# A change to a kernel

A Trainium2 kernel in raw Bass. Each change is traced through the code before it is run; then its result is given, and at the end why.

## The inputs

The reference program's inputs, by name, type and shape:

~~~text
x: float32 [32, 112, 512]
ctx_512: float32 [32, 375, 128]
L0_xattn_Wq: float32 [512, 512]
L0_xattn_Wkv_expand: float32 [1024, 128]
L0_xattn_Wout: float32 [512, 512]
L0_ffn_gate_w: float32 [8, 512]
L0_ffn_expert_fc1: float32 [8, 352, 512]
L0_ffn_expert_fc2: float32 [8, 352, 512]
L0_ffn_expert_proj: float32 [8, 512, 352]
L0_ffn_shared_fc1: float32 [1408, 512]
L0_ffn_shared_fc2: float32 [1408, 512]
L0_ffn_shared_proj: float32 [512, 1408]
L0_ffn_shared_gate_w: float32 [1, 512]
~~~

## The kernel

This version passes the check below. Parts that the changes do not touch are left out, as marked.

~~~python
from contextlib import ExitStack
import numpy as np
import concourse.bass as bass
from concourse import mybir
F32 = mybir.dt.float32
F32R = mybir.dt.float32r
I32 = mybir.dt.int32
ALU = mybir.AluOpType
ACT = mybir.ActivationFunctionType
AX = mybir.AxisListType
P = 128
SEQ = 112
C = 512
KC = C // P
HEADS = 16
HD = C // HEADS
LAT = 128
EXPERTS = 8
TB = 4
PEELED = 4
GT = TB * SEQ
HT = GT // 2
ST = 512
SB = ST // P
JOB = 256
JT = JOB // P
FE = 352
F_CHUNKS = [(0, 128), (128, 128), (256, 96)]
FS = 1408
SC = FS // P
EPS = 1e-5
MASKED = -3.0e38
SCALE = HD ** -0.5
def at_least(eng, sem, count):
    if isinstance(count, int) and count <= 0:
        return
    eng.wait_ge(sem, count)
TURNS = [((-1, stage, k), 0, bank) for stage, k, bank in
# ... lines 39 to 47 left out
class Turns:
    def __init__(self, batches):
        self.batches = batches
    def there(self, g, j, lag):
        if not isinstance(g, int):
            return True
        if j < 0:
            return g == 0
        return 0 <= g * TB + j - lag < self.batches
    def of(self, g, b):
        return [key for key, lag, bank in TURNS if bank == b and self.there(g, key[0], lag)]
    def nth(self, g, j, stage, part=0):
        if stage not in ("x0", "q0", "k0") and j < 0:
            g, j = g - 1, j + TB
        b = self.bank(stage, part)
        if isinstance(g, int):
            return sum(len(self.of(i, b)) for i in range(g)) + self.of(g, b).index((j, stage, part)) + 1
        all_of = [key for key, _, bank in TURNS if bank == b and key[0] >= 0]
        return sum(len(self.of(i, b)) for i in range(PEELED)) + (g - PEELED) * len(all_of) + all_of.index((j, stage, part)) + 1
    def bank(self, stage, part=0):
        return next(bank for key, _, bank in TURNS if key[1:] == (stage, part))
def build_program(nc, x, ctxT, wq, wkv, wout, gates, w_experts, w_shared, out):
    NB = x.shape[0]
    NG = NB // TB
    NTOK = NB * SEQ
    NJOBS = (2 * NTOK + EXPERTS * (JOB - 1)) // JOB
    LIST = -(-NTOK // JOB) * JOB
    CHUNKS = LIST // JOB
    SLOTS = (EXPERTS - 1) * LIST + (NJOBS - EXPERTS + 1) * JOB
    SLOTS = max(SLOTS, EXPERTS * LIST)
    NS = NTOK // ST
    assert NB % TB == 0 and NG >= 6 and SLOTS % P == 0 and NTOK % ST == 0 and NS >= 4
    WJ = 2 * KC * FE + 3 * C
    WS = (2 * KC + 4) * P
    ctx = ExitStack()
    with ctx:
        def sem(name):
            return ctx.enter_context(nc.semaphore(name))
        def keep(name, shape, dt=F32):
            return ctx.enter_context(nc.sbuf_tensor(name, shape, dt))
        x1_dram = nc.dram_tensor("x1_dram", [NTOK, C], F32).ap()
        normed_dram = nc.dram_tensor("normed_dram", [NTOK, C], F32).ap()
        normedT_dram = nc.dram_tensor("normedT_dram", [P, KC, NTOK], F32).ap()
        lists_dram = nc.dram_tensor("lists_dram", [SLOTS, 1], I32).ap()
        expert_out_dram = nc.dram_tensor("expert_out_dram", [NJOBS * JOB, C], F32).ap()
        route_dram = nc.dram_tensor("route_dram", [NTOK, 7], F32).ap()
        psum = ctx.enter_context(nc.psum_tensor("psum", [P, 8, 512], F32))
        def bank(b, rows=P, cols=512):
            return psum[0:rows, b, 0:cols]
        ident = keep("ident", [P, P])
        jobs_i = keep("jobs_i", [1, 2 * NJOBS], I32)
        prefer = keep("prefer", [P, TB, EXPERTS])
        moved = keep("moved", [P, SB, EXPERTS])
        wj_raw = keep("wj_raw", [P, WJ])
        phase_a = ExitStack()
        def sa(name, shape, dt=F32):
            return phase_a.enter_context(nc.sbuf_tensor(name, shape, dt))
        wq_hi, wq_lo = sa("wq_hi", [P, KC, C], F32R), sa("wq_lo", [P, KC, C], F32R)
        wkv_hi, wkv_lo = sa("wkv_hi", [P, 2 * C], F32R), sa("wkv_lo", [P, 2 * C], F32R)
        wout_hi, wout_lo = sa("wout_hi", [P, KC, C], F32R), sa("wout_lo", [P, KC, C], F32R)
        gates_sb = sa("gates_sb", [P, KC, EXPERTS + 1])
        ident_r = sa("ident_r", [SEQ, SEQ], F32R)
        mask_f = sa("mask_f", [SEQ, TB * SEQ])
        mask_r = sa("mask_r", [SEQ, TB * SEQ], F32R)
        before_f = sa("before_f", [SEQ, SEQ])
        ones_f = sa("ones_f", [SEQ, P])
        neg_half = sa("neg_half", [SEQ, 1])
        list_at = sa("list_at", [P, TB, EXPERTS])
        token_id = sa("token_id", [SEQ, TB], I32)
        zero_ids = sa("zero_ids", [P, SLOTS // P], I32)
        x_in = sa("x_in", [SEQ, TB, C])
        x_res = sa("x_res", [SEQ, 2, C])
        xn1 = sa("xn1", [SEQ, TB, C])
        stat1, stat2 = sa("stat1", [SEQ, 6]), sa("stat2", [SEQ, 6])
        mv1, mv2 = sa("mv1", [SEQ, 2, 2]), sa("mv2", [SEQ, 2, 2])
        rs1, rs2 = sa("rs1", [SEQ, 2, 2]), sa("rs2", [SEQ, 2, 2])
        xT_hi, xT_lo = sa("xT_hi", [P, KC, GT], F32R), sa("xT_lo", [P, KC, GT], F32R)
        ctx_in = sa("ctx_in", [LAT, GT])
        ctx_hi, ctx_lo = sa("ctx_hi", [LAT, GT], F32R), sa("ctx_lo", [LAT, GT], F32R)
        qT, kT = sa("qT", [P, KC, GT]), sa("kT", [P, KC, GT])
        v_sb = sa("v_sb", [SEQ, 2, C])
        smax = sa("smax", [SEQ, 4, 4])
        minus_max = sa("minus_max", [SEQ, 4, 4])
        probs = sa("probs", [SEQ, 2, HEADS, SEQ])
        probsT = sa("probsT", [SEQ, HEADS, SEQ])
        rsum = sa("rsum", [SEQ, 2, HEADS])
        rinv = sa("rinv", [SEQ, HEADS])
        rinv_wide = sa("rinv_wide", [SEQ, HEADS, HD])
        rinvT = sa("rinvT", [P, KC * SEQ])
        attnT = sa("attnT", [P, KC * SEQ])
        aT_hi, aT_lo = sa("aT_hi", [P, 2, KC, SEQ], F32R), sa("aT_lo", [P, 2, KC, SEQ], F32R)
        x1 = sa("x1", [SEQ, 2, C])
        xn2 = sa("xn2", [SEQ, 2, C])
# ... lines 141 to 149 left out
        chosen = sa("chosen", [SEQ, TB + 1, EXPERTS])
        jb = {n: sa("jb_" + n, [P, EXPERTS]) for n in ("total", "n", "end", "begin", "rows")}
        job_no = sa("job_no", [1, NJOBS, EXPERTS])
        job_w = sa("job_w", [1, NJOBS, EXPERTS])
# ... lines 154 to 157 left out
        def sc(name, shape, dt=F32):
            return phase_c.enter_context(nc.sbuf_tensor(name, shape, dt))
# ... lines 160 to 171 left out
        def sb(name, shape, dt=F32):
            return phase_b.enter_context(nc.sbuf_tensor(name, shape, dt))
        base = sb("base", [P, SB, C])
        ws_rest = [sb(n, [P, SC - 1, WS], F32R) for n in ("ws_hi", "ws_lo")]
        silu_s = sb("silu_s", [P, ST])
# ... lines 177 to 196 left out
        S = {n: sem(n) for n in names}
# ... lines 198 to 208 left out
        CN = ("wc_hi_made wc_split hc_hi_made hc_split gT_hi_made "
# ... lines 210 to 213 left out
        BN = ("ws_hi_made ws_split nT_loaded nT_hi_made nT_split hs_hi_made "
# ... lines 215 to 222 left out
        JOB_TURNS = {"h1": (4, 6, 4), "h2": (5, 7, 5), "xT": (6, 7, 4, 5)}
        JOB_NTH = {("h1", 0): 1, ("h1", 2): 2, ("xT", 2): 3, ("h2", 0): 1, ("h2", 2): 2, ("xT", 3): 3,
                   ("h1", 1): 1, ("xT", 0): 2, ("h2", 1): 1, ("xT", 1): 2}
        JOB_USES = {4: 3, 5: 3, 6: 2, 7: 2}
        def nth_c(n, stage, i):
            b = JOB_TURNS[stage][i]
            if stage == "xT":
                n = n - 1
                if isinstance(n, int) and n < 0:
                    return 1
            return 1 + n * JOB_USES[b] + JOB_NTH[stage, i]
        def jobs(eng, body):
            pairs = (NJOBS - 2 - 3) // 2
            for n in range(3):
                body(n, n % 2)
            with eng.Fori(0, pairs) as i:
                body(2 * i + 3, 1)
                body(2 * i + 4, 0)
            for n in range(3 + 2 * pairs, NJOBS):
                body(n, n % 2)
        def last_job(n):
            return isinstance(n, int) and n == NJOBS - 1
        def is_job(n):
            return not isinstance(n, int) or n < NJOBS
        def times(k, n, p):
            return (k // 2) * (n - p) + k
        W_PARTS = [slice(0, 2 * KC * FE), slice(2 * KC * FE, WJ)]
        def nth_b(g, i):
            return g * (6 if i % 2 == 0 else 5) + i // 2 + 1
        def wait_h_c(eng, n, i):
            eng.wait_ge(emptied_c[JOB_TURNS["h2"][i]], nth_c(n, "h2", i))
        def wait_h_s(eng, g, i):
            eng.wait_ge(emptied_b[5 + 2 * (i % 2)], nth_b(g, i))
        def shared_groups(eng, body):
            body(0)
            body(1)
            with eng.Fori(2, NS - 1) as g:
                body(g)
            body(NS - 1)
        HALVES = ((0, 1), (2, 3))
        turns = Turns(NB)
        nth, there = turns.nth, turns.there
        WEIGHTS = [(wkv, wkv_raw[:, :], wkv_hi[:, :], wkv_lo[:, :])]
# ... lines 266 to 269 left out
        SPLITS = [(0, *WEIGHTS[0][1:])]
# ... lines 271 to 274 left out
        def wait_filled(eng, g, j, stage, part=0):
            eng.wait_ge(filled[turns.bank(stage, part)], nth(g, j, stage, part))
        def wait_emptied(eng, g, j, stage, part=0):
            eng.wait_ge(emptied[turns.bank(stage, part)], nth(g, j, stage, part))
        def groups(eng, body, peeled):
            for g in range(PEELED):
                body(g)
            with eng.Fori(PEELED, NG - peeled) as g:
                body(g)
            for g in range(NG - peeled, NG + 2):
                body(g)
        def is_last(n):
            return isinstance(n, int) and n == NG
        def route_of(n):
            return route_last if is_last(n) else route
        def slots_of(n):
            return slots_last if is_last(n) else slots_i
        def routes(g):
            return not isinstance(g, int) or g >= 2
        def settled(eng):
            eng.sem_inc(S["waits_over"], 1)
        def is_first(g):
            return isinstance(g, int) and g == 0
        def half_of(j):
            return (HT, GT) if j < 2 else (0, HT)
        def halves_split(g, j):
            return 2 * g + (2 if j < 2 else 3)
        def front_ready(eng, g, j, stage, m):
            if j == 0 and is_first(g):
                wait_emptied(eng, 0, -1, stage + "0", m // 2)
            else:
                wait_emptied(eng, g, j - 2 + m // 2, stage)
        def before(g, n):
            return not isinstance(g, int) or g < n
# ... lines 309 to 316 left out
        def _(sp):
# ... lines 318 to 372 left out
            def load_group(g):
                if not is_first(g):
                    sp.wait_ge(S["nT_split"], KC * g)
                sp.dma_start(nT_in[:, :, :], normedT_groups[bass.ds(g, 1)].rearrange("a p k n -> (a p) k n")).then_inc(S["nT_loaded"], 16)
            def load_ids(n, p):
                if not (isinstance(n, int) and n < 2):
                    sp.wait_ge(gathered[p], times(16 * JT, n - 2, p))
                settled(sp)
                row = sp.value_load(jobs_i[0:1, bass.ds(n + NJOBS, 1)], min_val=0, max_val=SLOTS // JOB - 1)
                sp.dma_start(job_ids[p][:, :], lists_of[bass.ds(row, 1)].rearrange("a p j -> (a p) j")).then_inc(ids_loaded[p], 16)
            def load_weights(n, p):
                if not (isinstance(n, int) and n < 2):
                    sp.wait_ge(S["wc_split"], 2 * (n - 1))
                settled(sp)
                expert = sp.value_load(jobs_i[0:1, bass.ds(n, 1)], min_val=0, max_val=EXPERTS - 1)
                sp.dma_start(wj_raws[p][:, :], w_experts[bass.ds(expert, 1)].rearrange("a p n -> (a p) n")).then_inc(wjraw_loaded[p], 16)
# ... lines 389 to 392 left out
            def job_body(n, p):
                if is_job(n + 2):
                    load_ids(n + 2, p)
                    load_weights(n + 2, p)
                if last_job(n):
                    sp.wait_ge(S["wc_split"], 2 * NJOBS)
                    for i in range(2):
                        sp.dma_start(wj_raw[:, i * WS:(i + 1) * WS], w_shared[i]).then_inc(ws_loaded[i], 16)
                    load_group(0)
                sp.wait_ge(S["y_emptied"], JT * (n + 1))
                sp.dma_start(rows_of[bass.ds(n, 1)].rearrange("a p n -> (a p) n"),
                             y_c[:, :, :].rearrange("p j c -> p (j c)")).then_inc(S["y_stored"], 16)
# ... lines 405 to 409 left out
            def load_base(g):
                if not is_first(g):
                    sp.wait_ge(S["shared_added"], SB * g)
                    sp.dma_start(out_rows[bass.ds(g - 1, 1)].rearrange("a p b c -> (a p) b c"), base[:, :, :]).then_inc(S["out_stored"], 16)
                    sp.wait_ge(S["out_stored"], 16 * g)
                sp.dma_start(base[:, :, :], x1_groups[bass.ds(g, 1)].rearrange("a p b c -> (a p) b c")).then_inc(S["base_loaded"], 16)
                sp.dma_start(route_b[:, :, :], route_groups[bass.ds(g, 1)].rearrange("a p b f -> (a p) b f")).then_inc(S["route_b_loaded"], 16)
            for i in range(2, SC):
# ... lines 418 to 424 left out
            sp.wait_ge(S["shared_added"], SB * NS)
            sp.dma_start(out_rows[NS - 1], base[:, :, :]).then_inc(S["out_stored"], 16)
            sp.wait_ge(S["out_stored"], 16 * NS)
        @block.tensor
        def _(pe):
            def product(out_ap, pairs):
                n, last = 0, 3 * len(pairs) - 1
                for (ah, al), (bh, bl) in pairs:
                    for u, v in ((ah, bh), (ah, bl), (al, bh)):
                        mm = pe.matmul(out_ap, u, v, start=(n == 0), stop=(n == last))
                        n += 1
                return mm
            def take(g, j, stage, part=0):
                count = nth(g, j, stage, part) - 1
                b = turns.bank(stage, part)
                at_least(pe, emptied[b], count)
                return b
            def rows_across(b, j):
                for k in range(KC):
                    mm = pe.transpose(psum[:, b, k * SEQ:(k + 1) * SEQ], xn1[:, j, k * P:(k + 1) * P], ident[0:SEQ, 0:SEQ])
                mm.then_inc(filled[b], 1)
            def keys(b, ms, at, to):
                for i, m in enumerate(ms):
                    cols = slice(m * P, (m + 1) * P)
                    mm = product(psum[:, b, i * HT:(i + 1) * HT], [((wkv_hi[:, cols], wkv_lo[:, cols]), (ctx_hi[:, at:to], ctx_lo[:, at:to]))])
                mm.then_inc(filled[b], 1)
            def queries(b, ms, at, to):
                for i, m in enumerate(ms):
                    cols = slice(m * P, (m + 1) * P)
                    mm = product(psum[:, b, i * HT:(i + 1) * HT], [((wq_hi[:, k, cols], wq_lo[:, k, cols]), (xT_hi[:, k, at:to], xT_lo[:, k, at:to]))
                                                                   for k in range(KC)])
                mm.then_inc(filled[b], 1)
            def first_front():
                for j in range(2):
                    pe.wait_ge(S["xn1_ready"], j + 1)
                    rows_across(take(0, -1, "x0", j), j)
                pe.wait_ge(S["w_split"], 1)
                pe.wait_ge(S["ctx_split"], 1)
                for i in range(2):
                    keys(take(0, -1, "k0", i), HALVES[i], 0, HT)
                for j in range(2):
                    wait_emptied(pe, 0, -1, "x0", j)
                for i in range(2):
                    pe.wait_ge(S["w_split"], 2 + i)
                    queries(take(0, -1, "q0", i), HALVES[i], 0, HT)
                for j in range(2, 4):
                    pe.wait_ge(S["xn1_ready"], j + 1)
                    rows_across(take(0, -1, "x0", j), j)
            def next_front(g, j):
                at, to = half_of(j)
                if there(g, j, -2):
                    if j == 0 and is_first(g):
                        for i in (2, 3):
                            wait_emptied(pe, 0, -1, "x0", i)
                    elif j % 2 == 0:
                        wait_emptied(pe, g, j - 1, "xT")
                    queries(take(g, j, "q"), HALVES[j % 2], at, to)
                    pe.wait_ge(S["ctx_split"], halves_split(g, j))
                    keys(take(g, j, "k"), HALVES[j % 2], at, to)
                if there(g, j, -TB):
                    pe.wait_ge(S["xn1_ready"], g * TB + j + TB + 1)
                    rows_across(take(g, j, "xT"), j)
            def step(g, j):
                t = g * TB + j
                tok = slice(j * SEQ, (j + 1) * SEQ)
                if there(g, j, 0):
                    b = take(g, j, "value")
                    product(bank(b, SEQ), [((ctx_hi[:, tok], ctx_lo[:, tok]), (wkv_hi[:, C:2 * C], wkv_lo[:, C:2 * C]))]).then_inc(filled[b], 1)
                if there(g, j, 0):
                    for i in range(2):
                        if not (is_first(g) and j == 0):
                            pe.wait_ge(S["exp_done"], 2 * (t - 1) + i + 1)
                        elif i == 0:
                            pe.wait_ge(S["consts_copied"], 2)
                        for r in HALVES[i]:
                            pe.matmul(bank(r, SEQ, TB * SEQ), ident_r[:, :], mask_r[:, :], start=True, stop=False)
                    for m in range(KC):
                        if j % 2 == 0 and m % 2 == 0:
                            front_ready(pe, g, j, "q", m)
                            front_ready(pe, g, j, "k", m)
                        for r in range(4):
                            rows = slice(r * HD, (r + 1) * HD)
                            mm = pe.matmul(psum[0:SEQ, r, m * SEQ:(m + 1) * SEQ], qT[rows, m, tok], kT[rows, m, tok],
                                           start=False, stop=(m == KC - 1))
                    mm.then_inc(S["scores_done"], 1)
                if there(g, j, 1):
                    pe.wait_ge(S["exp_done"], 2 * t)
                    for i in range(4):
                        b = take(g, j, "probsT", i)
                        for r in range(4):
                            mm = pe.transpose(psum[0:SEQ, b, r * SEQ:(r + 1) * SEQ],
                                              probs[:, (j + 1) % 2, 4 * r + i, :], ident[0:SEQ, 0:SEQ])
                        mm.then_inc(filled[b], 1)
                if there(g, j, 1):
                    pe.wait_ge(S["rinv_spread"], t)
                    b = take(g, j, "sumT")
                    for m in range(KC):
                        mm = pe.transpose(psum[:, b, m * SEQ:(m + 1) * SEQ], rinv_wide[:, 4 * m:4 * m + 4, :].rearrange("s h d -> s (h d)"),
                                          ident[0:SEQ, 0:SEQ])
                    mm.then_inc(filled[b], 1)
                if there(g, j, 1):
                    wait_emptied(pe, g, j - 1, "value")
                    b = take(g, j, "outT")
                    for m in range(KC):
                        wait_emptied(pe, g, j, "probsT", m)
                        for r in range(4):
                            h = 4 * m + r
                            mm = pe.matmul(psum[r * HD:(r + 1) * HD, b, m * SEQ:(m + 1) * SEQ], v_sb[:, (j + 1) % 2, h * HD:(h + 1) * HD],
                                           probsT[:, h, :], start=True, stop=True)
                    mm.then_inc(filled[b], 1)
                def normT():
                    if there(g, j, 3):
                        pe.wait_ge(S["xn2_ready"], t - 2)
                        b = take(g, j, "normT")
                        for k in range(KC):
                            mm = pe.transpose(psum[:, b, k * SEQ:(k + 1) * SEQ], xn2[:, (j + 1) % 2, k * P:(k + 1) * P], ident[0:SEQ, 0:SEQ])
                        mm.then_inc(filled[b], 1)
                def proj():
                    if there(g, j, 2):
                        if is_first(g):
                            pe.wait_ge(S["w_split"], 4)
                        pe.wait_ge(S["attnT_split"], t - 1)
                        b = take(g, j, "proj")
                        product(bank(b, SEQ), [((aT_hi[:, j % 2, k, :], aT_lo[:, j % 2, k, :]), (wout_hi[:, k, :], wout_lo[:, k, :]))
                                               for k in range(KC)]).then_inc(filled[b], 1)
# ... lines 550 to 560 left out
                if j == 2 and routes(g):
                    pe.wait_ge(S["choice_ready"], g - 1)
                    b = take(g, j, "rank")
                    pe.matmul(bank(b, SEQ, TB * EXPERTS), before_f[:, :], rt["pick"][:, :, :].rearrange("p b e -> p (b e)"), start=True, stop=False)
                    pe.matmul(bank(b, SEQ, TB * EXPERTS), ones_f[:, 0:SEQ], chosen[:, 0:TB, :].rearrange("p b e -> p (b e)"),
                              start=False, stop=True).then_inc(filled[b], 1)
                next_front(g, j)
            def body(g):
                if is_first(g):
                    first_front()
                for j in range(TB):
                    step(g, j)
            pe.wait_ge(S["consts_made"], 8)
            groups(pe, body, 1)
            pe.wait_ge(S["exp_done"], 2 * NB)
            pe.wait_ge(S["choice_ready"], NG)
            pe.matmul(bank(0, P, EXPERTS), ones_f[:, :], chosen[:, TB, :], start=True, stop=True).then_inc(S["table_step"], 1)
            pe.wait_ge(S["table_ready"], 1)
            pe.sem_inc(S["phase_a_done"], 1)
            def take_c(n, stage, i):
                b = JOB_TURNS[stage][i]
                at_least(pe, emptied_c[b], nth_c(n, stage, i) - 1)
                return b
            def tokens(n, p, ks):
                for k in ks:
                    if k == 0:
                        pe.wait_ge(gathered[p], times(16 * JT, n, p))
                    b = take_c(n, "xT", k)
                    for j in range(JT):
                        mm = pe.transpose(psum[:, b, j * P:(j + 1) * P], xg[p][:, j, k * P:(k + 1) * P], ident[:, :])
                    mm.then_inc(filled_c[b], 1)
            def hidden(n, p, i):
                at, rows = F_CHUNKS[i]
                for c, stage in enumerate(("h1", "h2")):
                    b = take_c(n, stage, i)
                    pairs = []
                    for k in range(KC):
                        cols = slice(c * KC * FE + k * FE + at, c * KC * FE + k * FE + at + rows)
                        pairs.append(((wj_hi[p][:, cols], wj_lo[p][:, cols]), (gT_hi[:, k, :], gT_lo[:, k, :])))
                    product(bank(b, rows, JOB), pairs).then_inc(filled_c[b], 1)
            def project(n, p, i):
                rows = F_CHUNKS[i][1]
                pe.wait_ge(S["hc_split"], 3 * n + i + 1)
                if i == 0:
                    pe.wait_ge(S["wc_split"], 2 * (n + 1))
                    at_least(pe, S["y_emptied"], JT * n)
                cols = slice(2 * KC * FE + i * C, 2 * KC * FE + (i + 1) * C)
                w_hi, w_lo = wj_hi[p][0:rows, cols], wj_lo[p][0:rows, cols]
                for j in range(JT):
                    tok = slice(j * P, (j + 1) * P)
                    a_hi, a_lo = hc_hi[0:rows, i, tok], hc_lo[0:rows, i, tok]
                    for q, (u, v) in enumerate(((a_hi, w_hi), (a_hi, w_lo), (a_lo, w_hi))):
                        mm = pe.matmul(bank(j), u, v, start=(i == 0 and q == 0), stop=(i == 2 and q == 2))
# ... lines 614 to 645 left out
            def project_s(g, i):
# ... lines 647 to 653 left out
                for j in range(SB):
                    tok = slice(j * P, (j + 1) * P)
                    a_hi, a_lo = hs_hi[:, i % 2, tok], hs_lo[:, i % 2, tok]
                    for q, (u, v) in enumerate(((a_hi, w_hi), (a_hi, w_lo), (a_lo, w_hi))):
                        mm = pe.matmul(bank(j), u, v, start=(i == 0 and q == 0), stop=(i == SC - 1 and q == 2))
                mm.then_inc(S["proj_s_done"], 1)
            def shared_body(g):
                hidden_s(g, 0)
                for i in range(1, SC):
                    hidden_s(g, i)
                    project_s(g, i - 1)
                project_s(g, SC - 1)
            shared_groups(pe, shared_body)
        @block.scalar
        def _(act):
            def weights_hi(n):
                raw, hi, _ = SPLITS[n][1:]
                act.wait_ge(w_loaded[SPLITS[n][0]], 16)
                act.activation(hi, raw, ACT.Copy).then_inc(S["w_hi_made"], 1)
            def x_hi(g, j, stage, part, b):
                wait_filled(act, g, j, stage, part)
                seq = part if stage == "x0" else j
                act.activation(xT_hi[:, :, seq * SEQ:(seq + 1) * SEQ], bank(b, P, GT).rearrange("p (k s) -> p k s", k=KC),
                               ACT.Copy).then_inc(S["xT_hi_made"], 1)
            def evacuate(g, j, stage, part, dst, ms, at, to):
                b = turns.bank(stage, part)
                wait_filled(act, g, j, stage, part)
                act.activation(dst[:, ms[0]:ms[1] + 1, at:to], bank(b, P, GT).rearrange("p (m s) -> p m s", m=2),
                               ACT.Copy).then_inc(emptied[b], 1)
            def first_front():
                weights_hi(0)
                for j in range(2):
                    x_hi(0, -1, "x0", j, turns.bank("x0", j))
                weights_hi(1)
                weights_hi(2)
                for i in range(2):
                    evacuate(0, -1, "k0", i, kT, HALVES[i], 0, HT)
                for i in range(2):
                    evacuate(0, -1, "q0", i, qT, HALVES[i], 0, HT)
                for j in range(2, 4):
                    x_hi(0, -1, "x0", j, turns.bank("x0", j))
                weights_hi(3)
            def body(g):
                if is_first(g):
                    first_front()
                for j in range(TB):
                    t = g * TB + j
                    def rinv_to_rows():
                        b = turns.bank("sumT")
                        if there(g, j, 2):
                            wait_emptied(act, g, j - 1, "outT")
                        wait_filled(act, g, j, "sumT")
                        act.activation(rinvT[:, :], bank(b, P, GT), ACT.Copy).then_inc(emptied[b], 1)
# ... lines 707 to 717 left out
                    if there(g, j, 0):
                        at_least(act, S["rinv_made"], t - 1)
                        for i in range(2):
                            act.wait_ge(S["max_made"], 2 * t + i + 1)
                            for r in HALVES[i]:
                                for m in range(KC):
                                    done = act.activation(probs[:, j % 2, 4 * r + m, :], psum[0:SEQ, r, m * SEQ:(m + 1) * SEQ], ACT.Exp,
                                                          bias=minus_max[:, r, m:m + 1], scale=SCALE,
                                                          accum_out=rsum[:, j % 2, 4 * m + r:4 * m + r + 1])
# ... lines 727 to 746 left out
            def tokens_hi(n, ks):
                for k in ks:
                    if k == 0 and not (isinstance(n, int) and n == 0):
                        act.wait_ge(filled_c[5], nth_c(n - 1, "h2", 2))
                    b = JOB_TURNS["xT"][k]
                    act.wait_ge(filled_c[b], nth_c(n, "xT", k))
                    act.activation(gT_hi[:, k, :], bank(b, P, JOB), ACT.Copy).then_inc(S["gT_hi_made"], 1)
            def silu_c_of(n, i):
                rows = F_CHUNKS[i][1]
                b = JOB_TURNS["h1"][i]
                if not (isinstance(n, int) and n == 0):
                    wait_h_c(act, n - 1, i)
                act.wait_ge(filled_c[b], nth_c(n, "h1", i))
                act.activation(silu_c[0:rows, i, :], bank(b, rows, JOB), ACT.Silu).then_inc(emptied_c[b], 1)
            def h_hi_of(n, i):
                rows = F_CHUNKS[i][1]
                if not (isinstance(n, int) and n == 0):
                    act.wait_ge(S["y_filled"], n)
                wait_h_c(act, n, i)
                act.activation(hc_hi[0:rows, i, :], h_c[0:rows, i, :], ACT.Copy).then_inc(S["hc_hi_made"], 1)
            def split_ws_hi(i):
                act.wait_ge(ws_loaded[i % 2], 16 * (i // 2 + 1))
                act.activation(ws_hi[i], wj_raw[:, (i % 2) * WS:(i % 2 + 1) * WS], ACT.Copy).then_inc(S["ws_hi_made"], 1)
            def split_nT_hi(g):
                for k in range(KC):
                    if k == 0:
                        if not is_first(g):
                            act.wait_ge(filled_b[5], nth_b(g - 1, SC - 1))
                        act.wait_ge(S["nT_loaded"], 16 * (g + 1))
                    act.activation(nT_hi[:, k, :], nT_in[:, k, :], ACT.Copy).then_inc(S["nT_hi_made"], 1)
# ... lines 777 to 809 left out
                    act.wait_ge(filled_b[b], nth_b(g, i))
                    act.activation(silu_s[:, :], bank(b), ACT.Silu).then_inc(emptied_b[b], 1)
                    at_least(act, S["proj_s_done"], SC * g + i - 1)
                    wait_h_s(act, g, i)
                    act.activation(hs_hi[:, i % 2, :], h_s[:, :], ACT.Copy).then_inc(S["hs_hi_made"], 1)
                if not (isinstance(g, int) and g == NS - 1):
                    split_nT_hi(g + 1)
            act.wait_ge(S["phase_c_done"], 4)
            shared_groups(act, shared_body)
        @block.gpsimd
        def _(pool):
            pool.memset(ident[:, :], 0.0).then_inc(S["pow_step"], 1)
            pool.memset(mask_f[:, :], 0.0).then_inc(S["pow_step"], 1)
            pool.memset(before_f[:, :], 1.0).then_inc(S["pow_step"], 1)
            pool.memset(neg_half[:, :], -0.5).then_inc(S["consts_made"], 1)
            pool.memset(ones_f[:, :], 1.0).then_inc(S["consts_made"], 1)
            pool.memset(zero_ids[:, :], 0).then_inc(S["consts_made"], 1)
            pool.iota(token_id[:, :], pattern=[[SEQ, TB]], base=0, channel_multiplier=1).then_inc(S["consts_made"], 1)
            pool.iota(token_last[:, :], pattern=[[SEQ, TB]], base=(NG - 1) * GT, channel_multiplier=1).then_inc(S["consts_made"], 1)
            pool.wait_ge(S["pow_step"], 3)
            pool.affine_select(out=ident[:, :], in_=ident[:, :], compare_op=ALU.not_equal, fill=1.0, base=0,
                               pattern=[[-1, P]], channel_multiplier=1).then_inc(S["consts_made"], 1)
            pool.affine_select(out=mask_f[:, :], in_=mask_f[:, :], compare_op=ALU.is_ge, fill=MASKED, base=0,
                               pattern=[[0, TB], [-1, SEQ]], channel_multiplier=1).then_inc(S["consts_made"], 1)
            pool.affine_select(out=before_f[:, :], in_=before_f[:, :], compare_op=ALU.is_gt, fill=0.0, base=0,
                               pattern=[[1, SEQ]], channel_multiplier=-1).then_inc(S["consts_made"], 1)
            pool.wait_ge(S["consts_made"], 8)
            pool.dma_start(lists_dram.rearrange("(p n) a -> p (n a)", p=P), zero_ids[:, :]).then_inc(S["lists_zeroed"], 16)
            def inverse_root(mv, rs, slot, stats_sem, made_sem, n):
                at_least(pool, S[made_sem], 2 * n - 2)
                pool.wait_ge(S[stats_sem], n)
                settled(pool)
                pool.tensor_scalar(rs[:, slot, 0:1], mv[:, slot, 1:2], EPS, 1.0, ALU.add, ALU.mult).then_inc(S[made_sem], 1)
                pool.wait_ge(S[made_sem], 2 * n - 1)
                pool.tensor_tensor(rs[:, slot, 1:2], rs[:, slot, 0:1], neg_half[:, :], ALU.pow).then_inc(S[made_sem], 1)
            def split_context(n, g, half):
                at, to = half * HT, (half + 1) * HT
                if not is_first(g):
                    wait_filled(pool, g - 1, 2 * half + 1, "value")
                pool.wait_ge(S["ctx_loaded"], 16 * (g + 1))
                settled(pool)
                pool.tensor_scalar(ctx_hi[:, at:to], ctx_in[:, at:to], 1.0, 0.0, ALU.mult, ALU.add).then_inc(S["ctx_hi_made"], 1)
                pool.wait_ge(S["ctx_hi_made"], n)
                pool.tensor_tensor(ctx_lo[:, at:to], ctx_in[:, at:to], ctx_hi[:, at:to].bitcast(F32), ALU.subtract).then_inc(S["ctx_split"], 1)
            def scatter(n, items):
                pool.wait_ge(S["slots_ready"], n)
                settled(pool)
                for c, b in items:
                    pool.indirect_dma_start(out=lists_dram, out_offset=bass.IndirectOffsetOnAxis(ap=slots_of(n)[:, c, b:b + 1], axis=0),
                                            in_=(token_last if is_last(n) else token_id)[:, b:b + 1], in_offset=None).then_inc(S["lists_stored"], 16)
            ITEMS = [(c, b) for c in range(2) for b in range(TB)]
            def move_ids(n):
                pool.wait_ge(S["lists_stored"], 16 * 2 * TB * n)
                settled(pool)
                pool.tensor_scalar(token_id[:, :], token_id[:, :], float(GT), 1.0, ALU.add, ALU.mult).then_inc(S["ids_moved"], 1)
                pool.wait_ge(S["ids_moved"], n)
# ... lines 866 to 870 left out
            def body(g):
                for j in range(TB):
                    t = g * TB + j
                    if there(g, j, 1):
                        if there(g, j, 2):
                            wait_filled(pool, g, j - 1, "sumT")
                        pool.wait_ge(S["rinv_made"], t)
                        settled(pool)
                        pool.tensor_copy(rinv_wide[:, :, :], rinv[:, :].unsqueeze(2).to_broadcast([SEQ, HEADS, HD])).then_inc(S["rinv_spread"], 1)
                    if there(g, j, 3):
                        inverse_root(mv2, rs2, (j + 1) % 2, "stats2", "rstd2_made", t - 2)
# ... lines 882 to 909 left out
            def split_hi(n, p):
                pool.wait_ge(wjraw_loaded[p], times(16, n, p))
                if not (isinstance(n, int) and n < 2):
                    pool.wait_ge(S["y_filled"], n - 1)
                if isinstance(n, int) and n == 1:
                    pool.wait_ge(S["wc_hi_made"], 2)
                settled(pool)
                for part in W_PARTS:
                    pool.tensor_scalar(wj_hi[p][:, part], wj_raws[p][:, part], 1.0, 0.0, ALU.mult, ALU.add).then_inc(S["wc_hi_made"], 1)
            def gather(n, p):
                if not (isinstance(n, int) and n < 2):
                    for k in range(KC):
                        b = JOB_TURNS["xT"][k]
                        pool.wait_ge(filled_c[b], nth_c(n - 2, "xT", k))
                pool.wait_ge(ids_loaded[p], times(16, n, p))
                settled(pool)
                for j in range(JT):
                    pool.indirect_dma_start(out=xg[p][:, j, :], out_offset=None, in_=normed_dram,
                                            in_offset=bass.IndirectOffsetOnAxis(ap=job_ids[p][:, j:j + 1], axis=0)).then_inc(gathered[p], 16)
            gather(0, 0)
            gather(1, 1)
            def job_body(n, p):
                if not last_job(n):
                    split_hi(n + 1, 1 - p)
                if is_job(n + 2):
                    gather(n + 2, p)
# ... lines 936 to 940 left out
            pool.wait_ge(S["y_stored"], 16 * NJOBS)
            def shared_body(g):
                for b in range(SB):
                    at_least(pool, S["routed_added"], 2 * (SB * g + b - 1))
                    pool.wait_ge(S["slot_b_made"], g + 1)
                    settled(pool)
                    for c in range(2):
                        pool.indirect_dma_start(out=routed[:, b % 2, c, :], out_offset=None, in_=expert_out_dram,
                                                in_offset=bass.IndirectOffsetOnAxis(ap=slot_b[:, c, b:b + 1], axis=0)).then_inc(routed_loaded[b % 2], 16)
            shared_groups(pool, shared_body)
        @block.vector
        def _(dve):
            dve.wait_ge(S["consts_made"], 8)
            dve.tensor_copy(ident_r[:, :], ident[0:SEQ, 0:SEQ]).then_inc(S["consts_copied"], 1)
            dve.tensor_copy(mask_r[:, :], mask_f[:, :]).then_inc(S["consts_copied"], 1)
            for e in range(EXPERTS):
                dve.memset(prefer[:, :, e:e + 1], float(EXPERTS - e)).then_inc(S["consts_copied"], 1)
                dve.memset(list_at[:, :, e:e + 1], float(e * LIST)).then_inc(S["consts_copied"], 1)
            dve.memset(chosen[:, :, :], 0.0).then_inc(S["consts_copied"], 1)
            for n in range(NJOBS):
                dve.memset(job_no[:, n, :], float(n)).then_inc(S["consts_copied"], 1)
            CONSTS = 2 + 2 * EXPERTS + 1 + NJOBS
            def stats(src, stat, mv, slot, raw_sem, done_sem, n):
                at_least(dve, S[done_sem], n - 1)
                dve.bn_stats(stat[:, :], src).then_inc(S[raw_sem], 1)
                dve.wait_ge(S[raw_sem], n)
                settled(dve)
                dve.bn_aggr(mv[:, slot, :], stat[:, :]).then_inc(S[done_sem], 1)
            def stats1(j, n, loads):
                at_least(dve, S["xn1_ready"], n - 2)
                dve.wait_ge(x_loaded[j], 16 * loads)
                stats(x_in[:, j, :], stat1, mv1, j % 2, "stat1_raw", "stats1", n)
            def norm1(j, n):
                dve.wait_ge(S["rstd1_made"], 2 * n)
                dve.tensor_scalar(xn1[:, j, :], x_in[:, j, :], mv1[:, j % 2, 0:1], rs1[:, j % 2, 1:2],
                                  ALU.subtract, ALU.mult).then_inc(S["xn1_ready"], 1)
            def weights_lo(n):
                _, raw, hi, lo = SPLITS[n]
                dve.wait_ge(S["w_hi_made"], n + 1)
                dve.tensor_tensor(lo, raw, hi.bitcast(F32), ALU.subtract).then_inc(S["w_split"], 1)
            def x_lo(g, j, stage, part, n):
                b = turns.bank(stage, part)
                cols = slice((n % TB) * SEQ, (n % TB + 1) * SEQ) if isinstance(n, int) else slice((j % TB) * SEQ, (j % TB + 1) * SEQ)
                dve.wait_ge(S["xT_hi_made"], n + 1)
                dve.tensor_tensor(xT_lo[:, :, cols], bank(b, P, GT).rearrange("p (k s) -> p k s", k=KC),
                                  xT_hi[:, :, cols].bitcast(F32), ALU.subtract).then_inc(emptied[b], 1)
# ... lines 987 to 1002 left out
            SLOT_STEPS = 6
# ... lines 1004 to 1073 left out
            def chain(sem_name, n0):
                count = [0]
                def link(ins):
                    count[0] += 1
                    ins.then_inc(S[sem_name], 1)
                    dve.wait_ge(S[sem_name], n0 + count[0])
                return link, count
            wide = [SEQ, TB, EXPERTS]
            def spread(v):
                return v.unsqueeze(2).to_broadcast(wide)
            def spread_p(v):
                return v.unsqueeze(2).to_broadcast([P, SB, EXPERTS])
            def route_z(g):
                wait_emptied(dve, g, 2, "router")
                link, count = chain("z_step", g - 1)
                link(dve.tensor_reduce(rt1["m"][:, :], logits[:, :, 0:EXPERTS], AX.X, ALU.max))
                dve.tensor_tensor(rt["z"][:, :, :], logits[:, :, 0:EXPERTS], spread(rt1["m"][:, :]), ALU.subtract).then_inc(S["router_z"], 1)
                dve.tensor_copy(rt1["g"][:, :], logits[:, :, EXPERTS]).then_inc(S["router_z"], 1)
            CHOICE_STEPS = (10, 11)
# ... lines 1093 to 1109 left out
            def choice(n, link, c, left, one):
                route = route_of(n)
                link(dve.tensor_reduce(route[:, :, c], left[:, :, :], AX.X, ALU.max))
                link(dve.tensor_tensor(rt["eq"][:, :, :], left[:, :, :], spread(route[:, :, c]), ALU.is_equal))
                link(dve.tensor_tensor(rt["w"][:, :, :], rt["eq"][:, :, :], prefer[0:SEQ, :, :], ALU.mult))
                link(dve.tensor_reduce(route[:, :, 5 + c], rt["w"][:, :, :], AX.X, ALU.max))
                link(dve.tensor_tensor(one[:, :, :], prefer[0:SEQ, :, :], spread(route[:, :, 5 + c]), ALU.is_equal))
            def choose_second(n, link):
                link(dve.scalar_tensor_tensor(rt["rest"][:, :, :], rt["one1"][:, :, :], -2.0, rt["p"][:, :, :], ALU.mult, ALU.add))
                choice(n, link, 1, rt["rest"], rt["one2"])
                if isinstance(n, int) and n == 1:
                    dve.wait_ge(S["consts_copied"], CONSTS)
                link(dve.tensor_tensor(rt["pick"][:, :, :], rt["one1"][:, :, :], rt["one2"][:, :, :], ALU.add))
                link(dve.tensor_copy(chosen[:, 0, :], chosen[:, TB, :]))
                for b in range(TB - 1):
                    link(dve.tensor_tensor(chosen[:, b + 1, :], chosen[:, b, :], rt["pick"][:, b, :], ALU.add))
                dve.tensor_tensor(chosen[:, TB, :], chosen[:, TB - 1, :], rt["pick"][:, TB - 1, :], ALU.add).then_inc(S["choice_ready"], 1)
            def place(n):
                link, count = chain("slot_step", (n - 1) * SLOT_STEPS)
                wait_emptied(dve, n + 1, 2, "rank")
                if not (isinstance(n, int) and n == 1) and not is_last(n):
                    dve.wait_ge(S["lists_stored"], 16 * 2 * TB * (n - 1))
                for c, one in enumerate((rt["one1"], rt["one2"])):
                    link(dve.tensor_tensor(rt["eq"][:, :, :], rt["rank"][:, :, :], one[:, :, :], ALU.mult))
                    link(dve.tensor_reduce(route_of(n)[:, :, 3 + c], rt["eq"][:, :, :], AX.X, ALU.add))
                    link(dve.tensor_copy(slots_of(n)[:, c, :], route_of(n)[:, :, 3 + c]))
                assert count[0] == SLOT_STEPS
                dve.sem_inc(S["slots_ready"], 1)
            def body(g):
                for j in range(TB):
                    step(g, j)
                    if j == 2 and there(g, 0, 4):
                        route_z(g)
# ... lines 1143 to 1166 left out
            link(dve.tensor_scalar(jb["rows"][:, :], jb["begin"][:, :], float(JOB), None, ALU.mult))
            for b in range(SB):
                link(dve.tensor_tensor(moved[:, b, :], jb["rows"][:, :], list_at[:, b, :], ALU.subtract))
            dve.sem_inc(S["phase_a_done"], 1)
            def tokens_lo(n, ks):
                for k in ks:
                    b = JOB_TURNS["xT"][k]
                    dve.wait_ge(S["gT_hi_made"], KC * n + k + 1)
                    dve.tensor_tensor(gT_lo[:, k, :], bank(b, P, JOB), gT_hi[:, k, :].bitcast(F32), ALU.subtract).then_inc(emptied_c[b], 1)
            def h_of(n, i):
                rows = F_CHUNKS[i][1]
                b = JOB_TURNS["h2"][i]
                at_least(dve, S["hc_split"], 3 * (n - 1) + i + 1)
                dve.wait_ge(emptied_c[JOB_TURNS["h1"][i]], nth_c(n, "h1", i))
                dve.wait_ge(filled_c[b], nth_c(n, "h2", i))
                dve.tensor_tensor(h_c[0:rows, i, :], bank(b, rows, JOB), silu_c[0:rows, i, :], ALU.mult).then_inc(emptied_c[b], 1)
            def h_lo_of(n, i):
                rows = F_CHUNKS[i][1]
                dve.wait_ge(S["hc_hi_made"], 3 * n + i + 1)
                dve.tensor_tensor(hc_lo[0:rows, i, :], h_c[0:rows, i, :], hc_hi[0:rows, i, :].bitcast(F32), ALU.subtract).then_inc(S["hc_split"], 1)
            def split_lo(n, p, part):
                dve.wait_ge(S["wc_hi_made"], 2 * n + part + 1)
                cols = W_PARTS[part]
                dve.tensor_tensor(wj_lo[p][:, cols], wj_raws[p][:, cols], wj_hi[p][:, cols].bitcast(F32), ALU.subtract).then_inc(S["wc_split"], 1)
            def split_ws_lo(i):
                raw = wj_raw[:, (i % 2) * WS:(i % 2 + 1) * WS]
                dve.wait_ge(S["ws_hi_made"], i + 1)
                dve.tensor_tensor(ws_lo[i], raw, ws_hi[i].bitcast(F32), ALU.subtract).then_inc(S["ws_split"], 1)
            def split_nT_lo(g):
                for k in range(KC):
                    dve.wait_ge(S["nT_hi_made"], KC * g + k + 1)
                    dve.tensor_tensor(nT_lo[:, k, :], nT_in[:, k, :], nT_hi[:, k, :].bitcast(F32), ALU.subtract).then_inc(S["nT_split"], 1)
# ... lines 1199 to 1261 left out
_INS = ["x", "ctxT", "wq", "wkv", "wout", "gates", "w_experts", "w_shared"]
def chunked(w, k):
    return np.ascontiguousarray(w.reshape(k, w.shape[0] // k, w.shape[1]).transpose(1, 0, 2).reshape(w.shape[0] // k, -1))
# ... lines 1265 to 1278 left out
        for i, (at, n) in enumerate(F_CHUNKS):
# ... lines 1280 to 1282 left out
        rows = slice(i * P, (i + 1) * P)
# ... lines 1284 to 1288 left out
def kernel(**inputs):
# ... lines 1290 to 1294 left out
    for name in _INS:
        arrays["in_" + name] = laid[name]
        args.append(nc.dram_tensor("in_" + name, laid[name].shape, mybir.dt.from_np(laid[name].dtype), kind="ExternalInput").ap())
    args.append(nc.dram_tensor("out_x", laid["x"].shape, F32, kind="ExternalOutput").ap())
# ... lines 1299 to 1302 left out
~~~

## The check

Each version is built for the chip and then run in the instruction-level simulator with its race detector on. The run must end, and the outputs must be finite and agree with the reference within bounds. A version can fail by a data race, a semaphore race, a deadlock, NaN or inf, wrong values, a read of memory that it has not written, or a refusal by the build. The simulator fills memory that was never written with NaN and refuses most reads of bytes that still belong to an earlier tile.

## Change 1, to the kernel above

~~~diff
--- before.py
+++ after.py
@@ -4,6 +4,7 @@
 from concourse import mybir
 F32 = mybir.dt.float32
 F32R = mybir.dt.float32r
+BF16 = mybir.dt.bfloat16
 I32 = mybir.dt.int32
 ALU = mybir.AluOpType
 ACT = mybir.ActivationFunctionType
@@ -106,9 +107,8 @@
         wkv_hi, wkv_lo = sa("wkv_hi", [P, 2 * C], F32R), sa("wkv_lo", [P, 2 * C], F32R)
         wout_hi, wout_lo = sa("wout_hi", [P, KC, C], F32R), sa("wout_lo", [P, KC, C], F32R)
         gates_sb = sa("gates_sb", [P, KC, EXPERTS + 1])
-        ident_r = sa("ident_r", [SEQ, SEQ], F32R)
-        mask_f = sa("mask_f", [SEQ, TB * SEQ])
-        mask_r = sa("mask_r", [SEQ, TB * SEQ], F32R)
+        ident_r = sa("ident_r", [P, P], BF16)
+        mask_r = sa("mask_r", [P, 4, TB * SEQ], BF16)
         before_f = sa("before_f", [SEQ, SEQ])
         ones_f = sa("ones_f", [SEQ, P])
         neg_half = sa("neg_half", [SEQ, 1])
@@ -125,6 +125,7 @@
         ctx_in = sa("ctx_in", [LAT, GT])
         ctx_hi, ctx_lo = sa("ctx_hi", [LAT, GT], F32R), sa("ctx_lo", [LAT, GT], F32R)
         qT, kT = sa("qT", [P, KC, GT]), sa("kT", [P, KC, GT])
+        mask_f = qT
         v_sb = sa("v_sb", [SEQ, 2, C])
         smax = sa("smax", [SEQ, 4, 4])
         minus_max = sa("minus_max", [SEQ, 4, 4])
@@ -496,8 +497,12 @@
                             pe.wait_ge(S["exp_done"], 2 * (t - 1) + i + 1)
                         elif i == 0:
                             pe.wait_ge(S["consts_copied"], 2)
-                        for r in HALVES[i]:
-                            pe.matmul(bank(r, SEQ, TB * SEQ), ident_r[:, :], mask_r[:, :], start=True, stop=False)
+                        for b in range(4):
+                            for r in HALVES[i]:
+                                rows = slice(r * HD, (r + 1) * HD)
+                                at, to = b * HD, min((b + 1) * HD, SEQ)
+                                pe.matmul(psum[at:to, r, 0:TB * SEQ], ident_r[rows, r * HD:r * HD + to - at], mask_r[rows, b, :],
+                                          start=True, stop=False)
                     for m in range(KC):
                         if j % 2 == 0 and m % 2 == 0:
                             front_ready(pe, g, j, "q", m)
@@ -570,7 +575,7 @@
                     first_front()
                 for j in range(TB):
                     step(g, j)
-            pe.wait_ge(S["consts_made"], 8)
+            pe.wait_ge(S["consts_made"], 11)
             groups(pe, body, 1)
             pe.wait_ge(S["exp_done"], 2 * NB)
             pe.wait_ge(S["choice_ready"], NG)
@@ -688,6 +693,7 @@
                 weights_hi(2)
                 for i in range(2):
                     evacuate(0, -1, "k0", i, kT, HALVES[i], 0, HT)
+                act.wait_ge(S["consts_copied"], 2)
                 for i in range(2):
                     evacuate(0, -1, "q0", i, qT, HALVES[i], 0, HT)
                 for j in range(2, 4):
@@ -819,7 +825,7 @@
         @block.gpsimd
         def _(pool):
             pool.memset(ident[:, :], 0.0).then_inc(S["pow_step"], 1)
-            pool.memset(mask_f[:, :], 0.0).then_inc(S["pow_step"], 1)
+            pool.memset(mask_f[:, :, :], 0.0).then_inc(S["pow_step"], 1)
             pool.memset(before_f[:, :], 1.0).then_inc(S["pow_step"], 1)
             pool.memset(neg_half[:, :], -0.5).then_inc(S["consts_made"], 1)
             pool.memset(ones_f[:, :], 1.0).then_inc(S["consts_made"], 1)
@@ -829,11 +835,13 @@
             pool.wait_ge(S["pow_step"], 3)
             pool.affine_select(out=ident[:, :], in_=ident[:, :], compare_op=ALU.not_equal, fill=1.0, base=0,
                                pattern=[[-1, P]], channel_multiplier=1).then_inc(S["consts_made"], 1)
-            pool.affine_select(out=mask_f[:, :], in_=mask_f[:, :], compare_op=ALU.is_ge, fill=MASKED, base=0,
-                               pattern=[[0, TB], [-1, SEQ]], channel_multiplier=1).then_inc(S["consts_made"], 1)
+            for r in range(4):
+                rows = slice(r * HD, (r + 1) * HD)
+                pool.affine_select(out=mask_f[rows, :, :], in_=mask_f[rows, :, :], compare_op=ALU.is_ge, fill=MASKED, base=0,
+                                   pattern=[[HD, 4], [0, TB], [-1, SEQ]], channel_multiplier=1).then_inc(S["consts_made"], 1)
             pool.affine_select(out=before_f[:, :], in_=before_f[:, :], compare_op=ALU.is_gt, fill=0.0, base=0,
                                pattern=[[1, SEQ]], channel_multiplier=-1).then_inc(S["consts_made"], 1)
-            pool.wait_ge(S["consts_made"], 8)
+            pool.wait_ge(S["consts_made"], 11)
             pool.dma_start(lists_dram.rearrange("(p n) a -> p (n a)", p=P), zero_ids[:, :]).then_inc(S["lists_zeroed"], 16)
             def inverse_root(mv, rs, slot, stats_sem, made_sem, n):
                 at_least(pool, S[made_sem], 2 * n - 2)
@@ -950,9 +958,9 @@
             shared_groups(pool, shared_body)
         @block.vector
         def _(dve):
-            dve.wait_ge(S["consts_made"], 8)
-            dve.tensor_copy(ident_r[:, :], ident[0:SEQ, 0:SEQ]).then_inc(S["consts_copied"], 1)
-            dve.tensor_copy(mask_r[:, :], mask_f[:, :]).then_inc(S["consts_copied"], 1)
+            dve.wait_ge(S["consts_made"], 11)
+            dve.tensor_copy(ident_r[:, :], ident[:, :]).then_inc(S["consts_copied"], 1)
+            dve.tensor_copy(mask_r[:, :, :], mask_f[:, :, :]).then_inc(S["consts_copied"], 1)
             for e in range(EXPERTS):
                 dve.memset(prefer[:, :, e:e + 1], float(EXPERTS - e)).then_inc(S["consts_copied"], 1)
                 dve.memset(list_at[:, :, e:e + 1], float(e * LIST)).then_inc(S["consts_copied"], 1)
~~~

### Trace

1. The hunks in order.
- `BF16` is defined.
- `ident_r` becomes [128,128] bf16, `mask_r` becomes [128,4,448] bf16, and the separate `mask_f` tensor goes.
- `mask_f = qT`, an alias of an F32 [128,4,448] tensor.
- PE mask seeding: one matmul per bank becomes four (`b` 0..3) per bank `r`. The operands start at partition `32r`, the output at PSUM partition `32b`, each with `start=True`.
- PE start wait on `consts_made`: 8 becomes 11.
- ACT gains `wait_ge(consts_copied, 2)` before the `q0` evacuations into `qT`.
- Pool memset covers the 3-D `mask_f`.
- Pool: one `affine_select` becomes four, one per 32 partitions, each incrementing `consts_made`; Pool's wait becomes 11.
- DVE: the wait becomes 11; the two copies cast F32 to bf16 at the new shapes.

2. Does `consts_made` reach exactly 11? Increments: three memsets, two iotas, `ident` select, four mask selects, `before_f` select: 3+2+1+4+1 = 11. The old total was 8 with one mask select. All three printed waits ask for the full total, so no subset of increments meets them. Waits on this semaphore in left-out lines cannot be seen.

3. Does the alias fit? `qT` is [P, KC, GT] = [128,4,448], and `TB*SEQ` = 448. The pattern `[[HD,4],[0,TB],[-1,SEQ]]` counts 4·4·112 = 1792 = 4·448 elements per partition. The memset writes every byte, and `pool.wait_ge(S["pow_step"], 3)` orders it before the selects. The four selects touch disjoint partitions.

4. What values does the mask hold? At partition `32r+p`, block `b`, column `s`, the affine value is `channel + 32b − s`. The matmul needs `mask_r[32r+p, b, s]` to equal the old mask at query row `32b+p`, kept where `32b+p−s ≥ 0`. That holds if the channel index counts from the operand's first partition, with `base=0` for every `r`. If it counted absolute partitions, banks 1 to 3 would see `32r` future keys too many and the values would be wrong. The Trainium skill does not say which applies to `affine_select`. Its page "DVE: scalar operands, raw-bit mode, write accounting and state across instructions" states that DVE channels are counted from each instruction's start partition, which concerns another engine. The relative reading is the one under which the split into four instructions has a purpose, but the point stays open as a risk of wrong values.

5. Is `MASKED` finite in bf16? The largest bf16 value is about 3.39e38, and −3.0e38 rounds to a finite neighbour. The identity entries 0 and 1 are exact. The product is 1·(−3e38) plus 31 terms of 0·finite, so no inf arises. Adding a score to it stays finite, and `Exp` with `scale=SCALE` yields 0 as before.

6. Who orders the accesses to `qT`? Pool writes, then DVE reads after `consts_made ≥ 11`, then ACT overwrites after `consts_copied ≥ 2`. The PE reads `qT` after `front_ready`, which waits on the ACT evacuation. The second-half columns (224 to 448) are written by ACT later in its queue, behind the same wait, which blocks the queue. The PE therefore never reads mask values as queries.

7. Can `consts_copied ≥ 2` be met by other increments? All increments come from DVE: two copies, then memsets. VectorE's queue is strict FIFO, and the increments are attached to the instructions. The mask copy is now 1792 elements, followed by short memsets on other tensors. The count 2 already served the PE for exactly these two copies, and the increments come from one in-order engine, so the second is the `mask_r` copy. No cycle is added: DVE's copies depend only on Pool's opening instructions, which wait for nothing outside Pool.

8. Operand shapes of the seeding matmuls. For `r=0,b=0`: `ident_r[0:32, 0:32]`, `mask_r[0:32,0,:]`, output `psum[0:32,0,0:448]`. For `r=2,b=1`: `ident_r[64:96,64:96]`, output `psum[32:64,2,…]`. For `r=3,b=3`: `at,to` = 96,112, `ident_r[96:128, 96:112]` is K=32, M=16, output `psum[96:112,3,…]`. Each slice is an identity block, so output row `i` receives mask row `i`. Both operands start at the same partition, at 0/32/64/96, and the output starts at 0/32/64/96, which are the tile positions the skill page "TensorE: Matmul & The Clock Gate" allows. Both are bf16, the output is fp32, and 448 ≤ 512 columns. A 16-column output in the last column tile fits inside its 32.

9. Does each `start=True` spoil another's written-bits? The Trainium skill, "PSUM — Partial Sum Buffer", states that a first matmul clears the bits over its bank only on the quadrants it writes. In bank `r`, `b` = 0..3 write four different quadrants, so each clears its own quadrant and sets columns 0..447. The score matmuls `psum[0:SEQ, r, m*SEQ:(m+1)*SEQ]` with `start=False` span partitions 0..111, find all bits set and accumulate. The simulator follows these bits. A remaining doubt is a builder rule on an accumulation group opened by four smaller outputs; nothing printed shows one.

10. Is there a bank conflict between row tiles? That same page warns that different row tiles must not write one bank at once. Bank `r` is seeded only from row tile `32r`, and the score matmuls into bank `r` use `rows = slice(r*HD,(r+1)*HD)`, the same row tile. Consecutive seeds with different `r` go to different banks. The four seeds of one bank are different column tiles on disjoint partitions, which is allowed. The change removes the full-height matmul that previously preceded the row-tiled ones in each bank.

11. Against ACT's reads of banks 0..3: at `t=1`, `i=0` waits `exp_done ≥ 1` before banks 0 and 1, `i=1` waits `≥ 2` before banks 2 and 3; at `t=5` the counts are 9 and 10. The new loops sit under these waits and write only `HALVES[i]`. At `t=0` the wait is `consts_copied ≥ 2`. The increment of `exp_done` is left out. `scores_done` still rides on the last score matmul, and matmuls complete in program order.

12. Space per partition. Before: 448 + 1792 + 1792 = 4032 bytes. After: 256 + 3584 = 3840 bytes. SBUF use shrinks by 192 bytes. The body of the PE loop grows by 12 matmuls a step and needs no new registers, as all indices are static.

13. Weighing. No fault is certain on any schedule. The riskiest new access is ACT's overwrite of `qT` while it serves as `mask_f`, closed by `act.wait_ge(S["consts_copied"], 2)`. The possible faults, in the order met: a build refusal of the small tiled bf16 matmuls or the partition-offset selects, then wrong values if the channel index is absolute. The forecast is a pass.

Verdict before the run: it passes the check (chance of passing: 70 in 100).

### Result

The version failed with a data race.

~~~text
RaceCondition: Serialization hazard (Pool instruction with Q7 core 2 reading SBUF partitions 32-47 then Pool instruction with Q7 core 0 reading SBUF partitions 32-47): the earlier instruction is Pool instruction #14 and engine Pool is only synchronized with Pool instructions through #7 when the current instruction issues; two Q7 cores both reading, or both writing, the same 16 SBUF partitions at the same time can corrupt data and hang the Pool engine (seen on trn2 hardware). Make the Pool engine wait for the earlier instruction's completion before it issues the current one.
Earlier instruction:
I-9200 :  PL TensorScalarAffineSelect out=[dt.float32@ident_set:[[128, 128], [1, 128]]] in=[R[Pool_val_1065353216_9201], dt.float32@ident_set:[[128, 128], [1, 128]]] base=0 pattern=[[-1, 128]] channel_multiplier=1 compare_op=AluOpType.not_equal fill_value=nan  update:S[consts_made]++1
Current instruction:
I-9206 :  PL TensorScalarAffineSelect out=[dt.float32@qT_set+57344:[[1792, 32], [1, 1792]]] in=[R[Pool_val_-10374682_9207], dt.float32@qT_set+57344:[[1792, 32], [1, 1792]]] base=0 pattern=[[32, 4], [0, 4], [-1, 112]] channel_multiplier=1 compare_op=AluOpType.is_ge fill_value=nan  update:S[consts_made]++1
~~~

## Trying a fix

The message pairs Pool instruction #14, the `ident` select on partitions 0-127, with the `mask_f` select whose offset 57344 is 32·1792, so it starts at partition 32 (`r = 1`). Q7 cores count from the operand's start: core 2 reads partitions 32-47 for `ident`, core 0 reads them for the mask. `pool.wait_ge(S["pow_step"], 3)` covers only the first three memsets, not the `ident` select. The line `mask_f[rows, :, :]` set this off. Writes clash likewise with the `zero_ids` memset and the iotas, and the `before_f` select, after the masks, meets the same clash. A repair must separate the offset selects from full-height work on both sides. Moving `before_f` ahead and waiting for 3+2+1+1 = 7 does so with one wait; the existing wait for 11 closes the other side.

~~~diff
--- before.py
+++ after.py
@@ -836,10 +836,11 @@
             pool.affine_select(out=ident[:, :], in_=ident[:, :], compare_op=ALU.not_equal, fill=1.0, base=0,
                                pattern=[[-1, P]], channel_multiplier=1).then_inc(S["consts_made"], 1)
+            pool.affine_select(out=before_f[:, :], in_=before_f[:, :], compare_op=ALU.is_gt, fill=0.0, base=0,
+                               pattern=[[1, SEQ]], channel_multiplier=-1).then_inc(S["consts_made"], 1)
+            pool.wait_ge(S["consts_made"], 7)
             for r in range(4):
                 rows = slice(r * HD, (r + 1) * HD)
                 pool.affine_select(out=mask_f[rows, :, :], in_=mask_f[rows, :, :], compare_op=ALU.is_ge, fill=MASKED, base=0,
                                    pattern=[[HD, 4], [0, TB], [-1, SEQ]], channel_multiplier=1).then_inc(S["consts_made"], 1)
-            pool.affine_select(out=before_f[:, :], in_=before_f[:, :], compare_op=ALU.is_gt, fill=0.0, base=0,
-                               pattern=[[1, SEQ]], channel_multiplier=-1).then_inc(S["consts_made"], 1)
             pool.wait_ge(S["consts_made"], 11)
             pool.dma_start(lists_dram.rearrange("(p n) a -> p (n a)", p=P), zero_ids[:, :]).then_inc(S["lists_zeroed"], 16)
~~~

The wait for 7 needs every earlier increment of `consts_made`, so all full-height Pool work has completed before the first mask select. The four selects touch disjoint partitions, and the wait for 11 precedes later Pool work. The last four increments come after the new wait, so it counts none of them; the total stays 11 and no space is added. Left are the channel index of an offset select and the small bf16 seeds, which the first fault may have hidden. A pass is likely. Chance of passing: 83 in 100.

The patched version passed the check.

The pass confirms that completion waits on both sides of the offset selects end the reported hazard and that no other fault shows in the simulator; the patched version was not run on a chip. The patch cures the fault and keeps the whole change. It holds the `r = 0` select too, which starts at partition 0 and needs no wait, so that select's overlap with the earlier Pool work is given up. The `zero_ids`, iota and `before_f` clashes were not reported by any run.

## Why change 1 failed

The message supplies the rule: two Q7 cores must not both read, or both write, the same 16 partitions at once, whatever the tensor; it can corrupt data and hang the Pool engine, as seen on trn2. The Trainium skill's "GPSIMD Engine Reference" states that consecutive Pool instructions are no barrier between cores. Before the change these operands all started at partition 0, so each partition kept its core.

The trace in hindsight. Step 3 stopped short: "The four selects touch disjoint partitions." This is true among the four, but no step compared the new selects with their Pool neighbours on other tensors. The trace assumed that Pool instructions on different tensors need no ordering, and that the core serving a partition does not depend on the operand's start partition. The printed code showed the starts 32, 64 and 96, with no wait between `pow_step` ≥ 3 and `consts_made` ≥ 11.

Step 13 listed the offset selects only as a refusal or value risk. Its "No fault is certain on any schedule" was false, since the detector reported the unordered Pool pair, and its "riskiest new access", the overwrite of `qT`, was not the one that failed.

Step 4's open point is settled for the simulator only: the patched version keeps `base=0` for every `r` and its values agree. Step 11's counts hold (1, 2; 9, 10). Step 12's "grows by 12 matmuls" holds: 16 against 4.

To carry over. When Pool compute instructions have SBUF operands with different start partitions, find the 16-partition groups that different Q7 cores serve. Where two such instructions both read or both write one group, even on different tensors, check that the later one is issued after a wait for the earlier one's completion.
